# A change to a kernel

A Trainium2 kernel in raw Bass. Each change is traced through the code before it is run; then its result is given, and at the end why.

## The inputs

From the reference program:

~~~python
kernel_name = 'mk_conv_attn_hybrid_d2_conv_nhwc512_r2_d53e91'
~~~

The reference program's inputs, by name, type and shape:

~~~text
x: float32 [4, 32, 32, 256]
L0_conv_W_theta: float32 [256, 32]
L0_conv_b_theta: float32 [32]
L0_conv_W_phi: float32 [256, 32]
L0_conv_b_phi: float32 [32]
L0_conv_W_g: float32 [256, 32]
L0_conv_b_g: float32 [32]
L0_conv_W_out: float32 [32, 256]
L0_conv_b_out: float32 [256]
L1_attn_w_qkv: float32 [768, 256]
L1_attn_w_out: float32 [256, 256]
L1_attn_b_out: float32 [256]
L1_ffn_W_gate: float32 [256, 16]
L1_ffn_W1: float32 [16, 256, 512]
L1_ffn_W2: float32 [16, 512, 256]
~~~

## The kernel

This version passes the check below. Parts that the changes do not touch are left out, as marked.

~~~python
from contextlib import ExitStack
import concourse.bass as bass
from concourse import mybir
P = 128
ALU = mybir.AluOpType
ACT = mybir.ActivationFunctionType
AX = mybir.AxisListType
F32 = mybir.dt.float32
BF16 = mybir.dt.bfloat16
F32R = mybir.dt.float32r
I32 = mybir.dt.int32
U32 = mybir.dt.uint32
HEADS = 8
PINV_ITERS = 6
EPS_LN = 1e-5
HIGH_BITS = -4096
QUADS = 4
class Chain:
    def __init__(self, sem, per_pass=0):
        self.sem, self.per_pass, self.n = sem, per_pass, 0
    def link(self, eng, ins, i=None):
        self.n += 1
        ins.then_inc(self.sem, 1)
        eng.wait_ge(self.sem, self.n if i is None else i * self.per_pass + self.n)
    def close(self):
        assert self.n == self.per_pass, ("steps of a pass", self.n)
        self.n = 0
def conv_attn_nystrom_moe_kernel(
    nc, x, w_theta, b_theta, w_phi, b_phi, w_g, b_g, w_out0, b_out0, w_qkv, w_out1, b_out1, w_gate, w1, w2, out,
):
    B, HH, WW, D = x.shape
    N = HH * WW
    T = B * N
    NT = N // P
    TT = T // P
    KC = D // P
    F = w_theta.shape[1]
    HD = D // HEADS
    M = P
    RUN = N // M
    GH = P // HD
    NG = HEADS // GH
    E, _, H = w1.shape
    HC = H // P
    BLOCKS = 2 * T // P + E - 1
    COLS = BLOCKS + 1
    ROUNDS = BLOCKS // 4
    LAST = range(4 * ROUNDS, BLOCKS)
    NO_ROW = 4 * T
    HEAD_AT = [0, 1, 4, 5, 2, 3, 6, 7]
    PLACE = [HEAD_AT.index(h) for h in range(HEADS)]
    R2 = P // 2
    HALF = N // 2
# ... lines 54 to 57 left out
    rows_dram = nc.dram_tensor("rows_scratch", (T, D + 2), F32, kind="Internal").ap()
    with ExitStack() as ctx:
        def sb(name, shape, dt=F32):
            return ctx.enter_context(nc.sbuf_tensor(name, shape, dt))
        def sem(name):
            return ctx.enter_context(nc.semaphore(name))
        PS = ctx.enter_context(nc.psum_tensor("PS", [P, 8, 512], F32))
        ident = sb("ident", [P, P])
        stacked_ident = sb("stacked_ident", [P, HD])
        ones = sb("ones", [P, P])
        lower = sb("lower", [P, P])
        low = sb("low", [P, 5696])
        wT_qkv = low[:, 0:1536].rearrange("p (c n) -> p c n", c=KC)
        wT_out1 = low[:, 1536:2048].rearrange("p (c n) -> p c n", c=KC)
        w_tpg = low[:, 2048:2240].rearrange("p (c n) -> p c n", c=KC)
        xm = low[:, 2304:2560].rearrange("p (c m) -> p c m", c=KC)
        wo0_sb = low[:, 2560:2816]
        bias_col = sb("bias_col", [P, 1])
        bo0 = low[:, 2816:3072]
        bo1 = low[:, 3072:3328]
        wgate_sb = sb("wgate_sb", [P, KC, HD])
        wk_turned = sb("wk_turned", [P, KC, NG, P])
        q_lm_turned = sb("q_lm_turned", [P, NG, M])
        t2 = sb("t2", [P, NT, D])
        logits = sb("logits", [P, TT, E])
        arena = sb("arena", [P, 32 * 1024])
        xs = arena[:, 0:2048].rearrange("p (t d) -> p t d", d=D)
        xb = arena[:, 2048:4096].rearrange("p (t d) -> p t d", d=D)
        x1 = arena[:, 4096:6144].rearrange("p (t d) -> p t d", d=D)
        xn = arena[:, 6144:8192].rearrange("p (t d) -> p t d", d=D)
        xT = arena[:, 8192:10240].rearrange("p (c n) -> p c n", c=KC)
        theta_parts = sb("theta_parts", [P, N], F32R)
        phi_parts = sb("phi_parts", [P, N], F32R)
        uppers = arena[:, 10240:11264]
        tpgT = arena[:, 12288:13312]
        Pm = arena[:, 13312:15360].rearrange("p (b n) -> p b n", b=2)
        PT = arena[:, 15360:17408].rearrange("p (b n) -> p b n", b=2)
        qT = arena[:, 17408:19456].rearrange("p (c n) -> p c n", c=KC)
        kT = arena[:, 19456:21504].rearrange("p (c n) -> p c n", c=KC)
        x0T = arena[:, 30720:32768].rearrange("p (c n) -> p c n", c=KC)
        gateT = arena[:, 25600:25856]
        v = arena[:, 21504:23552].rearrange("p (t d) -> p t d", d=D)
        RX = arena[:, 23552:25600].rearrange("p (g h r m) -> p g h r m", g=NG, h=GH, r=2)
        AT = arena[:, 26624:27648].rearrange("p (g n) -> p g n", g=NG)
# ... lines 102 to 107 left out
        OT = low[:, 4864:5376].rearrange("p (b n) -> p b n", b=2)
# ... lines 109 to 118 left out
        BW = COLS
# ... lines 120 to 144 left out
        both = low[:, 1536:1792].bitcast(BF16)
        weighed = low[:, 1536:2560].rearrange("p (t k e) -> p t k e", k=2, e=E)
        probs = low[:, 2560:3072].rearrange("p (t e) -> p t e", e=E)
        ST = 4
# ... lines 149 to 171 left out
        tpg_loaded = sem("tpg_loaded")
# ... lines 173 to 186 left out
        x1_done = sem("x1_done")
        bulk_mm = sem("bulk_mm")
        bulk_dve = sem("bulk_dve")
        bulk_act = sem("bulk_act")
        tpg_mm = sem("tpg_mm")
        tpg_ready = sem("tpg_ready")
        uppers_ready = sem("uppers_ready")
        parts_dve = sem("parts_dve")
        parts_act = sem("parts_act")
        gt_mm = sem("gt_mm")
        g_ready = sem("g_ready")
        s_mm = sem("s_mm")
        s_max = sem("s_max")
        s_exp = sem("s_exp")
        t_mm = sem("t_mm")
# ... lines 202 to 258 left out
        def ahead(i, u, k):
            return not isinstance(i, int) or 4 * i + u + k < BLOCKS
# ... lines 261 to 266 left out
        PIECE_BANK = {n + 1: (7, 1)[n] if n < NG else (1, 6)[n % 2] for n in range(n_pieces)}
        piece_no = {pg: n + 1 for n, pg in enumerate(pieces)}
        BULK = 24
        FIRST = 4
        UNIT_BANK = dict(enumerate([6, 7, 4, 5, 2, 3, 6, 7, 0, 1, 4, 5, 2, 3, 0, 1, 4, 5, 6, 7, 4, 5, 4, 5]))
        UNIT_BANK.update({-4: 4, -3: 5, -2: 6, -1: 7})
        UNIT_PREV = {6: 0, 7: 1, 10: 2, 11: 3, 12: 4, 13: 5, 14: 8, 15: 9, 20: 16, 21: 17, 22: 20, 23: 21}
# ... lines 274 to 276 left out
        UNITS = 3 * NT
        RAW = 13312
        def s_banks(u):
            return 4 if NT <= u < 2 * NT else (4, 6)[u % 2]
        passed = {e: sem(f"passed_{e}") for e in ("pool", "pe", "dve", "sp", "act")}
        def apart(eng, name):
            eng.sem_inc(passed[name], 1)
        @block.gpsimd
        def _(pool):
# ... lines 286 to 303 left out
            def deviation(t, i):
                pool_steps.link(pool, pool.tensor_scalar(aggr[:, t, 2:3], aggr[:, t, 1:2], EPS_LN, None, ALU.add), i)
                return pool.tensor_tensor(aggr[:, t, 3:4], aggr[:, t, 2:3], minus_half[:], ALU.pow)
            def add_bias(j):
                pool.wait_ge(x_loaded, (j + 1) * 16)
                pool.tensor_tensor(xb, xs, bo0.unsqueeze(1).broadcast_to([P, NT, D]), ALU.add).then_inc(xb_ready, 1)
            add_bias(0)
            pool.wait_ge(prep_copied, 4)
# ... lines 312 to 316 left out
            with pool.Fori(0, B) as i:
                for t in range(NT + 1):
# ... lines 319 to 322 left out
                    if t >= 1:
                        pool.wait_ge(xn_ready, i * NT + t)
                        pool.tensor_tensor(x1[:, t - 1, :], x1[:, t - 1, :], bo1, ALU.add).then_inc(x1b_ready, 1)
                add_bias(i + 1)
                for t in range(NT):
# ... lines 328 to 338 left out
            def gather(n):
                pool.indirect_dma_start(xg[:, n % 4, :], None, rows_dram,
                                        bass.IndirectOffsetOnAxis(ap=token_of[:, n:n + 1], axis=0)).then_inc(xg_loaded[n % 4], 16)
            def add_rows(n):
                if n + 4 < BLOCKS:
                    pool.wait_ge(xt_mm, n + 1)
                    pool.wait_ge(parts_made, n + 1)
                    gather(n + 4)
                pool.wait_ge(y_copied, n + 3)
                pool.wait_ge(scatter_ok, n + 1)
                pool.indirect_dma_start(out_rows, bass.IndirectOffsetOnAxis(ap=row_of[:, n:n + 1], axis=0),
                                        y_sb[:, n % 4, :], None, bounds_check=T - 1, oob_is_err=False,
                                        compute_op=ALU.add).then_inc(y_stored[n % 4], 16)
            def scale_tiles(s, b, again):
                pool.wait_ge(hi_ready, s + 1)
                if again:
                    pool.wait_ge(sel_used, s - 1)
                apart(pool, "pool")
                tiles = tile_no[:].rearrange("p t k -> p (t k)")[:, bass.ds(s * (2 * ST), 2 * ST)]
                pool.tensor_tensor(hot_val[:, b, 1], hot_hi[:, b], tiles.unsqueeze(2).broadcast_to([P, 2 * ST, COLS]),
                                   ALU.mult).then_inc(tiles_scaled, 1)
# ... lines 360 to 370 left out
                add_rows(n)
        @block.sync
        def _(sp):
            load_x = lambda j: sp.dma_start(xs, x_dram.rearrange("p (b t) d -> b p t d", t=NT)[j]).then_inc(x_loaded, 16)
            load_x(0)
            c = lambda ap: ap.rearrange("(f o) -> f o", o=1)
            for k, (w, b) in enumerate(((w_theta, b_theta), (w_phi, b_phi), (w_g, b_g))):
                sp.dma_start(w_tpg[:, :, F * k:F * k + F], w.rearrange("(c p) f -> p c f", p=P)).then_inc(tpg_loaded, 16)
                sp.dma_start(bias_col[F * k:F * k + F, :], c(b)).then_inc(tpg_loaded, 16)
            sp.dma_start(arena[:, RAW:RAW + 6 * D].rearrange("p (r d) -> p r d", d=D),
                         w_qkv.rearrange("(r p) d -> p r d", p=P)).then_inc(raw_w_loaded, 16)
            sp.dma_start(arena[:, RAW + 6 * D:RAW + 8 * D].rearrange("p (r d) -> p r d", d=D),
                         w_out1.rearrange("(r p) d -> p r d", p=P)).then_inc(raw_w_loaded, 16)
            for dst, src in (
                *[(wo0_sb[F * j:F * j + F, :], w_out0) for j in range(QUADS)],
                (bo0, b_out0.partition_broadcast(P)), (bo1, b_out1.partition_broadcast(P)),
            ):
                sp.dma_start(dst, src).then_inc(weights_loaded, 16)
            sp.wait_ge(wgate_cleared, 1)
            sp.dma_start(wgate_sb[:, :, 0:E], w_gate.rearrange("(c p) e -> p c e", p=P)).then_inc(weights_loaded, 16)
            with sp.Fori(0, B - 1) as i:
                sp.wait_ge(x_loaded, (i + 1) * 16)
                sp.wait_ge(bulk_mm, i * BULK + FIRST)
                sp.wait_ge(xb_ready, i + 1)
                apart(sp, "sp")
                load_x(i + 1)
            sp.wait_ge(x_loaded, B * 16)
            sp.sem_inc(x_loaded, 16)
            sp.wait_ge(sample_done, B)
            sp.wait_ge(xn2_stored, 16 * B)
            def weights_in(e):
                sp.wait_ge(expert_dma[e % len(expert_dma)], 32 * (e // len(expert_dma) + 1))
                sp.sem_inc(experts_loaded, 1)
            for e in range(E):
                if e == 4:
                    sp.wait_ge(gates_made, 1)
                    sp.dma_start(rows_dram.rearrange("(t p) d -> p t d", p=P)[:, :, D:D + 2], gates[:]).then_inc(gates_stored, 16)
                loaded = expert_dma[e % len(expert_dma)]
                sp.dma_start(w1_sb.rearrange("p (e c h) -> p e c h", e=E, c=KC)[:, e],
                             w1.rearrange("e (c p) h -> p e c h", p=P)[:, e]).then_inc(loaded, 16)
                sp.dma_start(w2_sb.rearrange("p (e c d) -> p e c d", e=E, c=HC)[:, e],
                             w2.rearrange("e (c p) d -> p e c d", p=P)[:, e]).then_inc(loaded, 16)
                if e >= len(expert_dma) - 1:
                    weights_in(e - len(expert_dma) + 1)
            for e in range(E - len(expert_dma) + 1, E):
                weights_in(e)
            for n in range(4):
                if n >= 1:
                    sp.wait_ge(y_stored[n - 1], 16)
                sp.sem_inc(scatter_ok, 1)
            sp.wait_ge(release_ready, 1)
            with sp.Fori(4, BLOCKS) as n:
                landed = [sp.value_load(release[0:1, bass.ds(n, 1), u:u + 1].rearrange("p o u -> p (o u)"), min_val=16,
                                        max_val=16 * (ROUNDS + 1)) for u in range(4)]
                for u in range(4):
                    sp.wait_ge(y_stored[u], landed[u])
                sp.sem_inc(scatter_ok, 1)
            for u in range(4):
                sp.wait_ge(y_stored[u], 16 * (ROUNDS + (u < len(LAST))))
        def transposes(pe, dst_bank, srcs):
            for n, s in enumerate(srcs):
                mm = pe.transpose(PS[0:s.shape[1], dst_bank, n * P:n * P + s.shape[0]], s, ident[0:s.shape[0], 0:s.shape[0]])
            return mm
        @block.tensor
        def _(pe):
            pe.wait_ge(consts_ready, 1)
            i = 0
            def bulk_free(n):
                if n in UNIT_PREV:
                    last = UNIT_PREV[n]
                    pe.wait_ge(bulk_act if last % 2 else bulk_dve, (act_count if last % 2 else dve_count)(i, last))
            def bulk_done(n):
                pe.wait_ge(bulk_dve, dve_count(i, n))
                pe.wait_ge(bulk_act, act_count(i, n))
            def turn(n, src, half):
                for c in range(KC):
                    bulk_free(n + c)
                    srcs = [src[:, 4 * half + t, c * P:(c + 1) * P] for t in range(4)]
                    transposes(pe, UNIT_BANK[n + c], srcs).then_inc(bulk_mm, 1)
            def project(bank, w, m, half, src):
                for c in range(KC):
                    mm = pe.matmul(PS[0:m, bank, :], w[c], src[:, c, half * 512:half * 512 + 512],
                                   start=c == 0, stop=c == KC - 1)
                return mm
            def project_tpg(half):
                project(6 + half, [w_tpg[:, c, :] for c in range(KC)], 3 * F, half, x0T).then_inc(tpg_mm, 1)
            def turn_g(j):
                pe.wait_ge(tpg_ready, j * 2 + 2)
                apart(pe, "pe")
                for t in range(NT):
                    mm = pe.transpose(PS[:, 0, t * F:(t + 1) * F], tpgT[2 * F:3 * F, t * P:(t + 1) * P], ident[2 * F:3 * F, 2 * F:3 * F])
                mm.then_inc(gt_mm, 1)
            def parts_ready(j):
                pe.wait_ge(parts_dve, j * 2 + 2)
                pe.wait_ge(parts_act, j * 2 + 2)
            def scores(u, k):
                b = s_banks(u)
                if k == 0 and u == 2 * NT + 1:
                    pe.wait_ge(pinv_ev, (i + 1) * n_pieces)
                elif k == 0 and NT < u <= 2 * NT:
                    pe.wait_ge(s_exp, i * UNITS + u)
                elif k == 0 and u >= 2:
                    pe.wait_ge(s_exp, i * UNITS + u - 1)
                if u < NT:
                    mm = pe.matmul(PS[:, b + k, :], theta_parts[:, u * P:(u + 1) * P], phi_parts[:, k * 512:(k + 1) * 512],
                                   start=True, stop=True)
                elif u < 2 * NT:
                    g, j = divmod(u - NT, GH)
                    row = HD * ((j + 2 * k) % GH)
                    mm = pe.matmul(PS[:, b + k, :], (q_lm, q_lm_turned)[k][row:row + HD, g, :],
                                   kT[row:row + HD, g, k * 512:(k + 1) * 512], start=True, stop=True, tile_position=(row, 0))
                else:
                    t = u - 2 * NT
                    for a in range(2):
                        rows = slice(R2 * a, R2 * a + R2)
                        mm = pe.matmul(PS[:, b + a, k * D:(k + 1) * D], qT[rows, k, t * P:(t + 1) * P],
                                       kl_bd[rows, k, a * D:(a + 1) * D], start=True, stop=True, tile_position=(R2 * a, 0))
                if k == 1:
                    mm.then_inc(s_mm, 1)
            pe.wait_ge(x_loaded, 16)
            turn(-4, xs, 0)
            turn(-2, xs, 1)
            bulk_done(-1)
            pe.wait_ge(tpg_loaded, 16 * 6)
            for half in range(2):
                project_tpg(half)
            pe.wait_ge(raw_w_loaded, 32)
            raw = arena[:, RAW:RAW + 8 * D].rearrange("p (r d) -> p r d", d=D)
            for n in range(4):
                srcs = [raw[:, r, c * P:(c + 1) * P] for r in (2 * n, 2 * n + 1) for c in range(KC)]
                transposes(pe, n, srcs).then_inc(prep_mm, 1)
            pe.wait_ge(padded, 1)
            parts_ready(0)
            for k in range(2):
                scores(0, k)
            pe.wait_ge(prep_copied, 4)
            turn_g(0)
            pe.wait_ge(weights_loaded, 16 * 7)
            pe.wait_ge(wk_ready, 4)
            with pe.Fori(0, B) as i:
                def copied(u):
                    pe.wait_ge(t_act, i * UNITS + u + 1)
                def turn_probs(u, k):
                    if k == 0:
                        pe.wait_ge(s_exp, i * UNITS + u + 1)
                        if u >= 1:
                            copied(u - 1)
                    mm = transposes(pe, 2 + k, [Pm[:, u % 2, (4 * k + n) * P:(4 * k + n + 1) * P] for n in range(4)])
                    if k == 1:
                        mm.then_inc(t_mm, 1)
                def turn_inverses(t):
                    pe.wait_ge(inv_ready, i * NT + t + 1)
                    if t == 0:
                        pe.wait_ge(pr_used, i * UNITS + 2 * NT)
                    else:
                        pe.wait_ge(ot_ready, i * UNITS + 2 * NT + t)
                    for g in range(NG):
                        for j in range(QUADS):
                            h = g * GH + j
                            mm = pe.matmul(PS[HD * j:HD * j + HD, 0, g * P:(g + 1) * P], head_inv[:, t % 2, PLACE[h]:PLACE[h] + 1].broadcast_to([P, HD]),
                                           ident[:], start=True, stop=True, tile_position=(0, HD * j))
                    mm.then_inc(inv_mm, 1)
# ... lines 533 to 554 left out
                def finish(u):
# ... lines 556 to 566 left out
                    mm.then_inc(pr_mm, 1)
                def qk(n, r, half):
                    bulk_free(n)
                    w = [wk_turned[:, c, r - KC, :] if half and r >= KC else wT_qkv[:, c, r * P:(r + 1) * P] for c in range(KC)]
                    project(UNIT_BANK[n], w, P, half, xT).then_inc(bulk_mm, 1)
                for k in range(2):
                    scores(1, k)
# ... lines 574 to 607 left out
                def value_rows(n):
                    bulk_free(n)
                    for t2 in range(2):
                        t = 2 * (n - 12) + t2
                        for c in range(KC):
                            mm = pe.matmul(PS[:, UNIT_BANK[n], t2 * D:(t2 + 1) * D], xT[:, c, t * P:(t + 1) * P],
                                           wT_qkv[:, c, 2 * D:3 * D], start=c == 0, stop=c == KC - 1)
                    mm.then_inc(bulk_mm, 1)
# ... lines 616 to 673 left out
                def head_values(hs):
                    pe.wait_ge(pr_used, i * UNITS + NT + hs[-1] + 1)
                    for h in hs:
                        n = PLACE[h]
                        mm = pe.matmul(PS[:, 1, n * HD:(n + 1) * HD], RX[:, n // GH, n % GH, 1, :], W_sb[:, h, :],
                                       start=True, stop=True)
                    return mm
# ... lines 681 to 713 left out
                def gate():
                    for c in range(KC):
                        for j in range(QUADS):
                            mm = pe.matmul(PS[HD * j:HD * j + HD, 3, 0:D], wgate_sb[:, c, :], xT[:, c, j * D:(j + 1) * D],
                                           start=c == 0, stop=c == KC - 1, tile_position=(0, HD * j))
                    mm.then_inc(gate_mm, 1)
                pe.wait_ge(xn2_ready, (i + 1) * NT)
                turn(22, xn, 1)
                turn_g(i + 1)
                bulk_done(23)
                gate()
                parts_ready(i + 1)
                for k in range(2):
                    scores(0, k)
                pe.wait_ge(gate_ready, i + 1)
                apart(pe, "pe")
                transposes(pe, 1, [gateT[:, b * P:(b + 1) * P] for b in range(2)]).then_inc(gate_mm, 1)
            pe.wait_ge(hot_ready, 1)
            pe.matmul(PS[:, 0, :], lower_h[:], both, start=True, stop=True)
            pe.matmul(PS[:, 1, :], ones_h[:], both, start=True, stop=True).then_inc(rank_mm, 1)
            def place(s, b, first=False):
                pe.wait_ge(sel_ready, s + 1)
                pe.wait_ge(rows_scaled, s + 1)
                pe.wait_ge(tiles_scaled, s + 1)
                for j in range(2 * ST):
                    mm = pe.matmul(PS[:, 2, 0:2 * COLS], hot_lo[:, b, j, :], hot_val[:, b, :, j, :],
                                   start=first and j == 0, stop=False, skip_group_check=True)
                mm.then_inc(sel_used, 1)
# ... lines 742 to 748 left out
            def turn_rows(b, r, p):
                pe.wait_ge(xg_loaded[b], 16 * (r + 1))
                transposes(pe, p, [xg[:, b, c * P:(c + 1) * P] for c in range(KC)]).then_inc(xt_mm, 1)
            def hidden(n, p, again):
                pe.wait_ge(xgT_ready, n + 1)
                pe.wait_ge(w1_staged, n + 1)
                if again:
                    pe.wait_ge(gelu_done, n - 1)
                for hc in range(HC):
                    for c in range(KC):
                        mm = pe.matmul(PS[:, 2 + p, hc * P:(hc + 1) * P], w1_now[:, p, c * H + hc * P:c * H + (hc + 1) * P],
                                       xgT[:, p, c, :], start=c == 0, stop=c == KC - 1)
                mm.then_inc(h_mm, 1)
            def rows_out(n, p, e):
                pe.wait_ge(gelu_done, n + 1)
                pe.wait_ge(y_copied, n + 1)
                for c in range(HC):
                    mm = pe.matmul(PS[:, 6 + p, 0:D], hT[:, p, c, :], w2_sb[:, bass.ds(e * (HC * D) + c * D, D)],
                                   start=c == 0, stop=c == HC - 1)
                mm.then_inc(y_mm, 1)
            def expert_block(i, u, again=True):
                p = u % 2
                n = i * 4 + u
                if ahead(i, u, 1):
                    hidden(n + 1, 1 - p, again or u >= 1)
                if ahead(i, u, 2):
                    turn_rows((u + 2) % 4, i + (u + 2) // 4, p)
                rows_out(n, p, expert(n))
# ... lines 777 to 783 left out
                    expert_block(i, u)
            for u in range(len(LAST)):
                expert_block(ROUNDS, u)
        @block.scalar
        def _(act):
            act.wait_ge(padded, 1)
            act.wait_ge(tpg_loaded, 16 * 6)
            i = 0
            def bulk(n, dst, scale=1.0):
                act.wait_ge(bulk_mm, mm_count(i, n))
                act.activation(dst, PS[:, UNIT_BANK[n], :], ACT.Identity, scale=scale).then_inc(bulk_act, 1)
            def tpg_out(j, half):
                act.wait_ge(tpg_mm, j * 2 + half + 1)
                act.activation(tpgT[0:3 * F, half * 512:half * 512 + 512], PS[0:3 * F, 6 + half, :], ACT.Identity,
                               bias=bias_col[0:3 * F, :]).then_inc(tpg_ready, 1)
            def parts(j, half):
                cols = slice(half * 512, half * 512 + 512)
                act.wait_ge(uppers_ready, j * 2 + half + 1)
                act.copy(theta_parts[0:F, cols], uppers[0:F, cols])
                act.copy(theta_parts[F:2 * F, cols], uppers[0:F, cols])
                act.copy(phi_parts[0:F, cols], uppers[F:2 * F, cols])
                act.copy(phi_parts[2 * F:3 * F, cols], uppers[F:2 * F, cols]).then_inc(parts_act, 1)
            bulk(-3, x0T[:, 1, 0:512])
            bulk(-1, x0T[:, 1, 512:1024])
            for half in range(2):
                tpg_out(0, half)
            for half in range(2):
                parts(0, half)
            with act.Fori(0, B) as i:
                def exponentials(u):
                    act.wait_ge(s_max, i * UNITS + u + 1)
                    if u >= 2:
                        act.wait_ge(t_mm, i * UNITS + u - 1)
                    src = PS[:, s_banks(u):s_banks(u) + 2, :].rearrange("p b n -> p (b n)")
                    if u < 2 * NT:
                        if u == NT:
                            act.wait_ge(pr_used, i * UNITS + NT)
                        act.activation(Pm[:, u % 2, :], src, ACT.Exp, bias=neg_max[:, u % 2, 0:1],
                                       accum_out=row_sum[:, u % NT:u % NT + 1]).then_inc(s_exp, 1)
                    else:
                        for h in range(HEADS):
                            o = h * M
                            ins = act.activation(Pm[:, u % 2, o:o + M], src[:, o:o + M], ACT.Exp, bias=neg_max[:, u % 2, h:h + 1],
                                                 accum_out=head_sum[:, u % 2, h:h + 1])
                        ins.then_inc(s_exp, 1)
                def turned(u):
                    act.wait_ge(t_mm, i * UNITS + u + 1)
                    if u >= 2:
                        act.wait_ge(pv_mm, i * UNITS + u - 1)
                    act.copy(PT[:, u % 2, :], PS[:, 2:4, :].rearrange("p b n -> p (b n)")).then_inc(t_act, 1)
                exponentials(0)
                for s in range(NT):
# ... lines 836 to 853 left out
                for s in range(NT):
# ... lines 855 to 857 left out
                    if s == NT - 1:
                        bulk(17, x0T[:, 1, 0:512])
                bulk(19, xT[:, 1, 0:512])
                bulk(21, x0T[:, 1, 512:1024])
                for half in range(2):
                    tpg_out(i + 1, half)
                parts(i + 1, 0)
                bulk(23, xT[:, 1, 512:1024])
                parts(i + 1, 1)
            act.wait_ge(probs_in, 1)
            act.activation(probs, probs, ACT.Exp)
            act.activation(gates[:], gates[:], ACT.Exp).then_inc(probs_exp, 1)
            def scale_rows(s, b, again):
                act.wait_ge(hi_ready, s + 1)
                if again:
                    act.wait_ge(sel_used, s - 1)
                for k in range(2):
                    ins = act.activation(hot_val[:, b, 0, k::2, :], hot_hi[:, b, k::2, :], ACT.Copy, scale=row_no[:, k:k + 1])
                ins.then_inc(rows_scaled, 1)
            for b in range(2):
                scale_rows(b, b, False)
# ... lines 879 to 882 left out
            def stage_w1(n, p, again):
                e = act.value_load(expert_of[0:1, bass.ds(n, 1)], min_val=0, max_val=E - 1)
                act.wait_ge(experts_loaded, e + 1)
                if again:
                    act.wait_ge(h_mm, n - 1)
                apart(act, "act")
                act.copy(w1_now[:, p, :], w1_sb[:, bass.ds(e * (KC * H), KC * H)]).then_inc(w1_staged, 1)
            def gelu(i, u, again=True):
                p = u % 2
                n = i * 4 + u
                act.wait_ge(h_mm, n + 1)
                if again or u >= 2:
                    act.wait_ge(y_mm, n - 1)
                apart(act, "act")
                act.activation(hT[:, p].rearrange("p c n -> p (c n)"), PS[:, 2 + p, :], ACT.Gelu).then_inc(gelu_done, 1)
                if ahead(i, u, 2):
                    stage_w1(n + 2, p, True)
# ... lines 900 to 909 left out
        def _(dve):
# ... lines 911 to 925 left out
            i = 0
            def bulk(n, dst, scale=None):
                dve.wait_ge(bulk_mm, mm_count(i, n))
                src = PS[:, UNIT_BANK[n], :]
                if scale is not None:
                    cp = dve.tensor_scalar(dst, src, scale, None, ALU.mult)
                else:
                    cp = dve.tensor_copy(dst, src)
                cp.then_inc(bulk_dve, 1)
            def maxima(u, pass_no=None):
                dve.wait_ge(s_mm, (i if pass_no is None else pass_no) * UNITS + u + 1)
                if u >= 2:
                    dve.wait_ge(s_exp, i * UNITS + u - 1)
                src = PS[:, s_banks(u):s_banks(u) + 2, :].rearrange("p b n -> p (b n)")
                dst = neg_max[:, u % 2, 0:1]
                if u >= 2 * NT:
                    src, dst = src.rearrange("p (h m) -> p h m", m=M), neg_max[:, u % 2, :]
                dve.tensor_reduce(dst, src, AX.X, ALU.max, negate=True).then_inc(s_max, 1)
            def parts(j, half):
                cols = slice(half * 512, half * 512 + 512)
                dve.wait_ge(tpg_ready, j * 2 + half + 1)
                dve.tensor_scalar(uppers[0:2 * F, cols].bitcast(I32), tpgT[0:2 * F, cols].bitcast(I32), HIGH_BITS, None,
                                  ALU.bitwise_and).then_inc(uppers_ready, 1)
                dve.wait_ge(uppers_ready, j * 2 + half + 1)
                for dst, quarters, rows in ((theta_parts, (2, 3), slice(0, F)), (phi_parts, (1, 3), slice(F, 2 * F))):
                    for q in quarters:
                        ins = dve.tensor_tensor(dst[F * q:F * q + F, cols], tpgT[rows, cols], uppers[rows, cols], ALU.subtract)
                ins.then_inc(parts_dve, 1)
            def g_out(j):
                dve.wait_ge(gt_mm, j + 1)
                dve.tensor_copy(misc[:, 0, :], PS[:, 0, 0:NT * F]).then_inc(g_ready, 1)
            bulk(-4, x0T[:, 0, 0:512])
            bulk(-2, x0T[:, 0, 512:1024])
            for half in range(2):
                parts(0, half)
            maxima(0)
            for n in range(4):
                dve.wait_ge(prep_mm, n + 1)
                for r in (2 * n, 2 * n + 1):
                    src = PS[:, n, (r % 2) * D:(r % 2 + 1) * D].rearrange("p (c m) -> p c m", c=KC)
                    dst = wT_qkv[:, :, r * P:(r + 1) * P] if r < 6 else wT_out1[:, :, (r - 6) * P:(r - 5) * P]
                    cp = dve.tensor_copy(dst, src)
                cp.then_inc(prep_copied, 1)
            g_out(0)
            with dve.Fori(0, B) as i:
                link = lambda ins: dve_steps.link(dve, ins, i)
                def inverses(t):
                    u = 2 * NT + t
                    dve.wait_ge(s_exp, i * UNITS + u + 1)
                    if t >= 2:
                        dve.wait_ge(inv_mm, i * NT + t - 1)
                    dve.reciprocal(head_inv[:, t % 2, :], head_sum[:, u % 2, :]).then_inc(inv_ready, 1)
                def inverses_turned(t):
                    dve.wait_ge(inv_mm, i * NT + t + 1)
                    dve.tensor_copy(inv_T[:, t % 2, :], PS[:, 0, 0:D]).then_inc(inv_copied, 1)
                def out_t(u):
                    dve.wait_ge(pv_mm, i * UNITS + u + 1)
                    if u >= 2:
                        dve.wait_ge(pr_mm, i * UNITS + u - 1)
                    if u < 2 * NT:
                        dve.tensor_copy(OT[:, u % 2, 0:P], PS[:, 0, 0:P]).then_inc(ot_ready, 1)
                    else:
                        dve.wait_ge(inv_copied, i * NT + u - 2 * NT + 1)
                        dve.tensor_tensor(OT[:, u % 2, :], PS[:, 0, 256:512], inv_T[:, u % 2, :], ALU.mult).then_inc(ot_ready, 1)
                def moments(row, t, done):
                    link(dve.bn_stats(stats[:, 0:6], row))
                    apart(dve, "dve")
                    dve.bn_aggr(aggr[:, t, 0:2], stats[:, 0:6]).then_inc(done, 1)
                def norm(row, t):
                    return dve.tensor_scalar(xn[:, t, :], row, aggr[:, t, 0:1], aggr[:, t, 3:4], ALU.subtract, ALU.mult)
                def t2_row(t):
                    return t2[:, t, :]
                def norm0(t):
                    dve.wait_ge(dev_ready, i * NT + t + 1)
                    norm(x1[:, t, :], t).then_inc(xn_ready, 1)
                def norm1(t):
                    dve.wait_ge(dev2_ready, i * NT + t + 1)
                    norm(t2_row(t), t).then_inc(xn2_ready, 1)
                def rows0(t):
                    u = t
                    link(dve.reciprocal(row_inv[:, t:t + 1], row_sum[:, t:t + 1]))
                    dve.wait_ge(pr_mm, i * UNITS + u + 1)
                    dve.scalar_tensor_tensor(x1[:, t, :], PS[:, 1, 0:D], row_inv[:, t:t + 1], xb[:, t, :],
                                             ALU.mult, ALU.add).then_inc(pr_used, 1)
                    dve.wait_ge(pr_used, i * UNITS + u + 1)
                    moments(x1[:, t, :], t, x1_done)
                def rows1(t):
                    u = 2 * NT + t
                    dve.wait_ge(pr_mm, i * UNITS + u + 1)
                    dve.wait_ge(x1b_ready, i * NT + t + 1)
                    dve.tensor_tensor(t2_row(t), PS[:, 1, 0:D], x1[:, t, :], ALU.add).then_inc(pr_used, 1)
                    dve.wait_ge(pr_used, i * UNITS + u + 1)
                    apart(dve, "dve")
                    moments(t2_row(t), t, x2_done)
# ... lines 1020 to 1041 left out
                for c in range(KC):
                    ins = dve.tensor_reduce(xm[:, c, :], xT[:, c, :].rearrange("p (m r) -> p m r", r=RUN), AX.X, ALU.add)
                ins.then_inc(xm_ready, 1)
                bulk(8, qT[:, 0, 512:1024], scale=HD ** -0.5)
                bulk(10, kT[:, 0, 512:1024])
# ... lines 1047 to 1051 left out
                for a in range(2):
                    dve.tensor_scalar(q_lm_turned[R2 * (1 - a):R2 * (2 - a)].rearrange("p g m -> p (g m)"),
                                      PS[R2 * a:R2 * (a + 1), 6, 0:NG * M], HD ** -0.5 / RUN, None, ALU.mult)
                dve.tensor_scalar(q_lm.rearrange("p g m -> p (g m)"), PS[:, 6, 0:NG * M], HD ** -0.5 / RUN, None, ALU.mult).then_inc(lm_ready, 1)
                scale_c = small[:, 8:16]
                heads = lambda ap: ap.rearrange("p (h m) -> p h m", m=M)
                spread = lambda ap: ap.unsqueeze(2).broadcast_to([P, GH, M])
                for g in range(NG):
                    bank = heads(PS[:, PIECE_BANK[g + 1], :])
                    dve.wait_ge(pinv_mm, i * n_pieces + g + 1)
                    link(dve.tensor_reduce(small[:, 16 + 4 * g:20 + 4 * g], bank, AX.X, ALU.max, negate=True))
                    dve.tensor_tensor(RX[:, g, :, 1, :], bank, spread(small[:, 16 + 4 * g:20 + 4 * g]), ALU.add).then_inc(pinv_in, 1)
                bulk(12, v[:, 0:2, :].rearrange("p t d -> p (t d)"))
                maxima(NT)
# ... lines 1066 to 1072 left out
                def inverse_piece(p, g, pair):
                    k = piece_no[(p, g, pair)]
                    dve.wait_ge(pinv_mm, i * n_pieces + k)
                    done = lambda ins: ins.then_inc(pinv_ev, 1)
                    A, bank = RX[:, g, :, 1, :], PS[:, PIECE_BANK[k], :]
                    if p == "transpose":
# ... lines 1079 to 1098 left out
                for s in range(NT + 2):
# ... lines 1100 to 1102 left out
                    if s >= 2:
                        h = s - 2
                        link(dve.reciprocal(row_inv[:, h:h + 1], row_sum[:, h:h + 1]))
                        dve.wait_ge(pr_mm, i * UNITS + NT + h + 1)
                        dve.tensor_scalar(W_sb[:, h, :], PS[:, 0, 256:256 + HD], row_inv[:, h:h + 1], None, ALU.mult).then_inc(pr_used, 1)
                    mine = slot_pieces.get(s, [])
                    for piece in mine[0:1]:
# ... lines 1110 to 1118 left out
                for s in range(NT + 3):
# ... lines 1120 to 1133 left out
                    if s == NT:
                        bulk(18, xT[:, 0, 0:512])
                        bulk(20, x0T[:, 0, 512:1024])
                    if s + 2 < NT:
                        maxima(2 * NT + s + 2)
                    if 1 <= s <= NT:
                        out_t(2 * NT + s - 1)
                norm1(NT - 1)
                parts(i + 1, 0)
                bulk(22, xT[:, 0, 512:1024])
                parts(i + 1, 1)
                g_out(i + 1)
                dve.wait_ge(gate_mm, 2 * i + 1)
                dve.tensor_copy(gateT, PS[:, 3, 0:D]).then_inc(gate_ready, 1)
                maxima(0, i + 1)
                dve.wait_ge(gate_mm, 2 * i + 2)
                for b in range(2):
# ... lines 1151 to 1160 left out
            dve.tensor_tensor(gates[:], top[:, :, 0:2], spread(top[:, :, 0], 2), ALU.subtract)
            dve.tensor_tensor(probs, logits[:], spread(top[:, :, 0], E), ALU.subtract).then_inc(probs_in, 1)
            for t in range(TT):
                ins = dve.max_index(out=top_i[:, t, :], in_max=top[:, t, :], in_values=logits[:, t, :])
# ... lines 1165 to 1168 left out
            by_t = lambda ap: ap.rearrange("p (t e) -> p t e", e=E)
            dve.tensor_tensor(by_t(both), oh[:, :, 0, :], oh[:, :, 1, :], ALU.add).then_inc(hot_ready, 1)
            dve.wait_ge(probs_exp, 1)
            link(dve.tensor_reduce(prob_sum[:, 0, :], probs, AX.X, ALU.add))
# ... lines 1173 to 1197 left out
            def select(s, b, again):
                mine = bass.ds(s * (2 * ST), 2 * ST)
                row_of_all = lambda ap, n: ap[:].unsqueeze(1).broadcast_to([P, 2 * ST, n])
                if again:
                    dve.wait_ge(rows_scaled, s - 1)
                    dve.wait_ge(tiles_scaled, s - 1)
                    dve.wait_ge(sel_used, s - 1)
                dve.tensor_tensor(hot_hi[:, b], row_of_all(iota_hi, COLS), spread(pos_hi[:, mine], COLS),
                                  ALU.is_equal).then_inc(hi_ready, 1)
                dve.tensor_tensor(hot_lo[:, b], row_of_all(iota_lo, P), spread(pos_lo[:, mine], P), ALU.is_equal).then_inc(sel_ready, 1)
# ... lines 1208 to 1220 left out
            link(dve.tensor_scalar(slot[:, 1, :], slot[:, 0, :], 0.0, float(NO_ROW), ALU.is_equal, ALU.mult))
            dve.tensor_scalar(token_of[:], slot_i[:], 1, None, ALU.logical_shift_right).then_inc(tokens_ready, 1)
            link(dve.tensor_scalar(pick_i[:], slot_i[:], 1, None, ALU.bitwise_and))
            link(dve.tensor_copy(slot[:, 3, :], token_of[:]))
# ... lines 1225 to 1230 left out
            def first_blocks():
                e = slot[:, 2, :]
                link(dve.memset(first_of[:, 0, 0:1], 0.0))
                link(dve.tensor_tensor(first_of[:, 0, 1:BW], e[:, 1:BW], e[:, 0:BW - 1], ALU.not_equal))
                link(dve.tensor_tensor(first_of[:, 0, :], first_of[:, 0, :], block_no[:], ALU.mult))
                link(dve.tensor_tensor_scan(first_of[:, 1, :], first_of[:, 0, :], zero_col[:].broadcast_to([P, BW]), 4.0, ALU.max, ALU.add))
                for u in range(4):
                    ins = dve.tensor_scalar(release[:, :, u], first_of[:, 1, :], float(3 - u), None, ALU.add)
                link(ins)
                dve.tensor_scalar(release[:], release[:], 2, 4, ALU.logical_shift_right, ALU.logical_shift_left).then_inc(release_ready, 1)
            def rows_turned(n, p, u):
                dve.wait_ge(xt_mm, n + 1)
                dve.tensor_tensor(gate_parts[:, u, :], xg[:, u, D:D + 2],
                                  pick_of[:, bass.ds(n, 1), :].rearrange("p o k -> p (o k)"), ALU.mult).then_inc(parts_made, 1)
                dve.tensor_copy(xgT[:, p].rearrange("p c n -> p (c n)"), PS[:, p, 0:D]).then_inc(xgT_ready, 1)
                dve.wait_ge(parts_made, n + 1)
                dve.tensor_tensor(slot_gate[:, u:u + 1], gate_parts[:, u, 0:1], gate_parts[:, u, 1:2], ALU.add).then_inc(gate_picked, 1)
            rows_turned(0, 0, 0)
            rows_turned(1, 1, 1)
            first_blocks()
            def rows_weighed(i, u, again):
                n, p = i * 4 + u, u % 2
                if ahead(i, u, 2):
                    rows_turned(n + 2, p, (u + 2) % 4)
                dve.wait_ge(gate_picked, n + 1)
                dve.wait_ge(y_mm, n + 1)
                if again:
                    dve.wait_ge(y_stored[u], i * 16)
                dve.tensor_scalar(y_sb[:, u, :], PS[:, 6 + p, 0:D], slot_gate[:, u:u + 1], None, ALU.mult).then_inc(y_copied, 1)
            for u in range(4):
                rows_weighed(0, u, False)
# ... lines 1262 to 1266 left out
_INS = ['x', 'L0_conv_W_theta', 'L0_conv_b_theta', 'L0_conv_W_phi', 'L0_conv_b_phi', 'L0_conv_W_g', 'L0_conv_b_g',
        'L0_conv_W_out', 'L0_conv_b_out', 'L1_attn_w_qkv', 'L1_attn_w_out', 'L1_attn_b_out', 'L1_ffn_W_gate',
        'L1_ffn_W1', 'L1_ffn_W2']
_OUTS = [((4, 32, 32, 256), 'float32')]
def kernel(**inputs):
# ... lines 1272 to 1277 left out
    for name in _INS:
        a = _np.ascontiguousarray(inputs[name])
        arrays[f"in_{name}_dram"] = a
        args.append(nc.dram_tensor(f"in_{name}_dram", a.shape, _mybir.dt.from_np(a.dtype), kind="ExternalInput").ap())
    for i, (shape, dtype) in enumerate(_OUTS):
        dt = _mybir.dt.from_np(_np.dtype(dtype))
        args.append(nc.dram_tensor(f"out_{i}_dram", shape, dt, kind="ExternalOutput").ap())
# ... lines 1285 to 1288 left out
~~~

## The check

Each version is built for the chip and then run in the instruction-level simulator with its race detector on. The run must end, and the outputs must be finite and agree with the reference within bounds. A version can fail by a data race, a semaphore race, a deadlock, NaN or inf, wrong values, a read of memory that it has not written, or a refusal by the build. The simulator fills memory that was never written with NaN and refuses most reads of bytes that still belong to an earlier tile.

## Change 1, to the kernel above

~~~diff
--- before.py
+++ after.py
@@ -13,7 +13,6 @@
 HEADS = 8
 PINV_ITERS = 6
 EPS_LN = 1e-5
-HIGH_BITS = -4096
 QUADS = 4
 class Chain:
     def __init__(self, sem, per_pass=0):
@@ -69,7 +68,7 @@
         low = sb("low", [P, 5696])
         wT_qkv = low[:, 0:1536].rearrange("p (c n) -> p c n", c=KC)
         wT_out1 = low[:, 1536:2048].rearrange("p (c n) -> p c n", c=KC)
-        w_tpg = low[:, 2048:2240].rearrange("p (c n) -> p c n", c=KC)
+        w_tpg = low[:, 2048:2304].rearrange("p (c n) -> p c n", c=KC)
         xm = low[:, 2304:2560].rearrange("p (c m) -> p c m", c=KC)
         wo0_sb = low[:, 2560:2816]
         bias_col = sb("bias_col", [P, 1])
@@ -86,9 +85,7 @@
         x1 = arena[:, 4096:6144].rearrange("p (t d) -> p t d", d=D)
         xn = arena[:, 6144:8192].rearrange("p (t d) -> p t d", d=D)
         xT = arena[:, 8192:10240].rearrange("p (c n) -> p c n", c=KC)
-        theta_parts = sb("theta_parts", [P, N], F32R)
-        phi_parts = sb("phi_parts", [P, N], F32R)
-        uppers = arena[:, 10240:11264]
+        phi = arena[0:2 * F, 10240:10240 + HALF]
         tpgT = arena[:, 12288:13312]
         Pm = arena[:, 13312:15360].rearrange("p (b n) -> p b n", b=2)
         PT = arena[:, 15360:17408].rearrange("p (b n) -> p b n", b=2)
@@ -190,9 +187,7 @@
         bulk_act = sem("bulk_act")
         tpg_mm = sem("tpg_mm")
         tpg_ready = sem("tpg_ready")
-        uppers_ready = sem("uppers_ready")
-        parts_dve = sem("parts_dve")
-        parts_act = sem("parts_act")
+        phi_ready = sem("phi_ready")
         gt_mm = sem("gt_mm")
         g_ready = sem("g_ready")
         s_mm = sem("s_mm")
@@ -374,7 +369,7 @@
             load_x = lambda j: sp.dma_start(xs, x_dram.rearrange("p (b t) d -> b p t d", t=NT)[j]).then_inc(x_loaded, 16)
             load_x(0)
             c = lambda ap: ap.rearrange("(f o) -> f o", o=1)
-            for k, (w, b) in enumerate(((w_theta, b_theta), (w_phi, b_phi), (w_g, b_g))):
+            for k, (w, b) in enumerate(((w_theta, b_theta), (w_theta, b_theta), (w_phi, b_phi), (w_g, b_g))):
                 sp.dma_start(w_tpg[:, :, F * k:F * k + F], w.rearrange("(c p) f -> p c f", p=P)).then_inc(tpg_loaded, 16)
                 sp.dma_start(bias_col[F * k:F * k + F, :], c(b)).then_inc(tpg_loaded, 16)
             sp.dma_start(arena[:, RAW:RAW + 6 * D].rearrange("p (r d) -> p r d", d=D),
@@ -453,16 +448,16 @@
                                    start=c == 0, stop=c == KC - 1)
                 return mm
             def project_tpg(half):
-                project(6 + half, [w_tpg[:, c, :] for c in range(KC)], 3 * F, half, x0T).then_inc(tpg_mm, 1)
+                project(6 + half, [w_tpg[:, c, :] for c in range(KC)], P, half, x0T).then_inc(tpg_mm, 1)
             def turn_g(j):
                 pe.wait_ge(tpg_ready, j * 2 + 2)
                 apart(pe, "pe")
                 for t in range(NT):
-                    mm = pe.transpose(PS[:, 0, t * F:(t + 1) * F], tpgT[2 * F:3 * F, t * P:(t + 1) * P], ident[2 * F:3 * F, 2 * F:3 * F])
+                    mm = pe.transpose(PS[:, 0, t * F:(t + 1) * F], tpgT[3 * F:4 * F, t * P:(t + 1) * P], ident[3 * F:4 * F, 3 * F:4 * F])
                 mm.then_inc(gt_mm, 1)
-            def parts_ready(j):
-                pe.wait_ge(parts_dve, j * 2 + 2)
-                pe.wait_ge(parts_act, j * 2 + 2)
+            def phi_in(j):
+                pe.wait_ge(tpg_ready, j * 2 + 2)
+                pe.wait_ge(phi_ready, j * 2 + 2)
             def scores(u, k):
                 b = s_banks(u)
                 if k == 0 and u == 2 * NT + 1:
@@ -472,8 +467,9 @@
                 elif k == 0 and u >= 2:
                     pe.wait_ge(s_exp, i * UNITS + u - 1)
                 if u < NT:
-                    mm = pe.matmul(PS[:, b + k, :], theta_parts[:, u * P:(u + 1) * P], phi_parts[:, k * 512:(k + 1) * 512],
-                                   start=True, stop=True)
+                    rows = slice(F * k, F * k + F)
+                    mm = pe.matmul(PS[:, b + k, :], tpgT[rows, u * P:(u + 1) * P], phi[rows, :], start=True, stop=True,
+                                   tile_position=(F * k, 0))
                 elif u < 2 * NT:
                     g, j = divmod(u - NT, GH)
                     row = HD * ((j + 2 * k) % GH)
@@ -491,7 +487,7 @@
             turn(-4, xs, 0)
             turn(-2, xs, 1)
             bulk_done(-1)
-            pe.wait_ge(tpg_loaded, 16 * 6)
+            pe.wait_ge(tpg_loaded, 16 * 8)
             for half in range(2):
                 project_tpg(half)
             pe.wait_ge(raw_w_loaded, 32)
@@ -500,7 +496,7 @@
                 srcs = [raw[:, r, c * P:(c + 1) * P] for r in (2 * n, 2 * n + 1) for c in range(KC)]
                 transposes(pe, n, srcs).then_inc(prep_mm, 1)
             pe.wait_ge(padded, 1)
-            parts_ready(0)
+            phi_in(0)
             for k in range(2):
                 scores(0, k)
             pe.wait_ge(prep_copied, 4)
@@ -722,7 +718,7 @@
                 turn_g(i + 1)
                 bulk_done(23)
                 gate()
-                parts_ready(i + 1)
+                phi_in(i + 1)
                 for k in range(2):
                     scores(0, k)
                 pe.wait_ge(gate_ready, i + 1)
@@ -787,28 +783,19 @@
         @block.scalar
         def _(act):
             act.wait_ge(padded, 1)
-            act.wait_ge(tpg_loaded, 16 * 6)
+            act.wait_ge(tpg_loaded, 16 * 8)
             i = 0
             def bulk(n, dst, scale=1.0):
                 act.wait_ge(bulk_mm, mm_count(i, n))
                 act.activation(dst, PS[:, UNIT_BANK[n], :], ACT.Identity, scale=scale).then_inc(bulk_act, 1)
             def tpg_out(j, half):
                 act.wait_ge(tpg_mm, j * 2 + half + 1)
-                act.activation(tpgT[0:3 * F, half * 512:half * 512 + 512], PS[0:3 * F, 6 + half, :], ACT.Identity,
-                               bias=bias_col[0:3 * F, :]).then_inc(tpg_ready, 1)
-            def parts(j, half):
-                cols = slice(half * 512, half * 512 + 512)
-                act.wait_ge(uppers_ready, j * 2 + half + 1)
-                act.copy(theta_parts[0:F, cols], uppers[0:F, cols])
-                act.copy(theta_parts[F:2 * F, cols], uppers[0:F, cols])
-                act.copy(phi_parts[0:F, cols], uppers[F:2 * F, cols])
-                act.copy(phi_parts[2 * F:3 * F, cols], uppers[F:2 * F, cols]).then_inc(parts_act, 1)
+                act.activation(tpgT[:, half * 512:half * 512 + 512], PS[:, 6 + half, :], ACT.Identity,
+                               bias=bias_col[:]).then_inc(tpg_ready, 1)
             bulk(-3, x0T[:, 1, 0:512])
             bulk(-1, x0T[:, 1, 512:1024])
             for half in range(2):
                 tpg_out(0, half)
-            for half in range(2):
-                parts(0, half)
             with act.Fori(0, B) as i:
                 def exponentials(u):
                     act.wait_ge(s_max, i * UNITS + u + 1)
@@ -861,9 +848,7 @@
                 bulk(21, x0T[:, 1, 512:1024])
                 for half in range(2):
                     tpg_out(i + 1, half)
-                parts(i + 1, 0)
                 bulk(23, xT[:, 1, 512:1024])
-                parts(i + 1, 1)
             act.wait_ge(probs_in, 1)
             act.activation(probs, probs, ACT.Exp)
             act.activation(gates[:], gates[:], ACT.Exp).then_inc(probs_exp, 1)
@@ -941,23 +926,19 @@
                 if u >= 2 * NT:
                     src, dst = src.rearrange("p (h m) -> p h m", m=M), neg_max[:, u % 2, :]
                 dve.tensor_reduce(dst, src, AX.X, ALU.max, negate=True).then_inc(s_max, 1)
-            def parts(j, half):
-                cols = slice(half * 512, half * 512 + 512)
-                dve.wait_ge(tpg_ready, j * 2 + half + 1)
-                dve.tensor_scalar(uppers[0:2 * F, cols].bitcast(I32), tpgT[0:2 * F, cols].bitcast(I32), HIGH_BITS, None,
-                                  ALU.bitwise_and).then_inc(uppers_ready, 1)
-                dve.wait_ge(uppers_ready, j * 2 + half + 1)
-                for dst, quarters, rows in ((theta_parts, (2, 3), slice(0, F)), (phi_parts, (1, 3), slice(F, 2 * F))):
-                    for q in quarters:
-                        ins = dve.tensor_tensor(dst[F * q:F * q + F, cols], tpgT[rows, cols], uppers[rows, cols], ALU.subtract)
-                ins.then_inc(parts_dve, 1)
+            def phi_out(j, half):
+                dve.wait_ge(tpg_mm, j * 2 + half + 1)
+                apart(dve, "dve")
+                dve.tensor_scalar(phi[F * half:F * half + F, :], PS[2 * F:3 * F, 6 + half, :], bias_col[2 * F:3 * F, :], None,
+                                  ALU.add).then_inc(phi_ready, 1)
             def g_out(j):
                 dve.wait_ge(gt_mm, j + 1)
                 dve.tensor_copy(misc[:, 0, :], PS[:, 0, 0:NT * F]).then_inc(g_ready, 1)
             bulk(-4, x0T[:, 0, 0:512])
             bulk(-2, x0T[:, 0, 512:1024])
+            dve.wait_ge(tpg_loaded, 16 * 8)
             for half in range(2):
-                parts(0, half)
+                phi_out(0, half)
             maxima(0)
             for n in range(4):
                 dve.wait_ge(prep_mm, n + 1)
@@ -1139,9 +1120,9 @@
                     if 1 <= s <= NT:
                         out_t(2 * NT + s - 1)
                 norm1(NT - 1)
-                parts(i + 1, 0)
+                phi_out(i + 1, 0)
                 bulk(22, xT[:, 0, 512:1024])
-                parts(i + 1, 1)
+                phi_out(i + 1, 1)
                 g_out(i + 1)
                 dve.wait_ge(gate_mm, 2 * i + 1)
                 dve.tensor_copy(gateT, PS[:, 3, 0:D]).then_inc(gate_ready, 1)
~~~

### Trace

1. Hunks in order.
   - `HIGH_BITS` is deleted.
   - `w_tpg` grows from 192 to 256 columns of `low`.
   - `theta_parts`, `phi_parts` and `uppers` go. `phi` becomes `arena[0:2F, 10240:10240+HALF]`.
   - Semaphores `uppers_ready`, `parts_dve`, `parts_act` go; `phi_ready` arrives.
   - SP loads theta twice, then phi and g: eight DMAs on `tpg_loaded`.
   - `project_tpg` writes 128 rows of banks 6 and 7. `turn_g` reads rows 3F:4F.
   - `parts_ready` becomes `phi_in`. `scores` for u < NT uses tpgT and phi with row tiles.
   - ACT `tpg_out` covers 128 partitions; ACT `parts` goes.
   - DVE `parts` becomes `phi_out`, reading PSUM banks 6 and 7.

2. Sizes. The old `w_tpg` has 192 = KC·3F columns with KC = 2, so F = 32 and 4F = 128. The new range 2048:2304 gives 128 columns per c and ends exactly where `xm = low[:, 2304:2560]` starts. For k = 0..3 the DMAs fill columns 32k to 32k+31 and the matching rows of `bias_col`, so all 256 columns and 128 bias rows have a writer. SBUF use shrinks by the two [P, N] tensors.

3. Loads against waits. Eight DMAs of 16 make 128. PE and ACT wait `16 * 8`, and DVE gains `dve.wait_ge(tpg_loaded, 16 * 8)` before its first `bias_col` read. Is a shared count unsafe? The Trainium skill's DMA page warns that a partial count does not tell which transfer has landed. Here the wait is for the complete total of the only eight increments, so everything has landed.

4. Row meaning. After projection, tpgT rows 0:32 and 32:64 both hold theta, 64:96 phi, 96:128 g. `turn_g` reads 96:128 with `ident[3F:4F, 3F:4F]`, a 32×32 identity block, and writes 8·32 = 256 columns of bank 0, as before. Start partition 96 is among the starts 0/32/64/96 the TensorE page lists. How the builder infers a tile position for an unannotated transpose at 96 is not printed.

5. `phi_out(j, half)`. `phi[F*half:F*half+F, :]` takes PS rows 64:96 of bank 6+half plus `bias_col[64:96]`. With N = 1024, HALF = 512, so phi row group 0 holds keys 0..511 and group 1 holds 512..1023. Operands are one PSUM tensor, one pointer scalar starting at the same partition, and an SBUF output starting in another quadrant. `q_lm_turned` writes are also partition-shifted from PSUM by DVE, so the shift is no new form. The operands are legal for VectorE.

6. `scores(u, k)`, u < NT. k = 0: stationary `tpgT[0:32, u*128:...]`, moving `phi[0:32, :]`, bank b. k = 1: rows 32:64, bank b+1, `tile_position=(32, 0)`. Each contracts 32 features: theta rows against one half of the keys. The old form summed upper and lower parts, (U+L)·(U+L), which equals the full product; fp32 gives the same value within rounding. Could two row tiles collide in one bank? For u = 0 they hit banks 4 and 5, for u = 1 banks 6 and 7, for u = 7 again 6 and 7. k always selects the next bank, so a pair never shares one. `s_mm` is on k = 1, and matmuls complete in program order.

7. Waits lost with `parts_ready`. `phi_in(j)` waits `tpg_ready >= 2j+2` and `phi_ready >= 2j+2`. Prologue: both ACT halves and both DVE halves give 2 and 2. At i = 0's end, j = 1 needs 4 and 4: `tpg_out(1, 0..1)` and `phi_out(1, 0..1)` supply them. At i = B-1, j = B needs 2B+2, and both loops still run those calls. Both semaphores have one producer engine each, so no semaphore race appears.

8. Bank reuse. Now two readers drain banks 6 and 7. Next PE writer of those banks is `scores(1, k)` in the following pass, which has no wait of its own (u = 1). `phi_in` stands before `scores(0)`, and covers both ACT's read and DVE's read. Units 22 and 23 use banks 4 and 5, and `turn_g` bank 0, the gate banks 3 and 1. No PE overwrite slips in.

9. Lifetime of tpgT and phi. They now stay live until `scores(NT-1)`. tpgT is next written by `tpg_out(i+1)`, behind `tpg_mm`, which PE raises after that pass's scores; TensorE completes in order. phi is next written by `phi_out(i+1)`, behind the same `tpg_mm`. In the printed arena map nothing else covers 10240:10752 or 12288:13312 (xT ends at 10240, Pm and RAW start at 13312). The names on lines 102 to 107 are not printed.

10. Deadlock check. `phi_out(i+1, 0)` waits `tpg_mm`, where the old `parts` waited `tpg_ready`, itself behind `tpg_mm`; the new wait is weaker. It follows `norm1(NT-1)`, which feeds PE's `turn(22)`. `bulk(22)` precedes `phi_out(i+1, 1)`, and `turn(22)` needs nothing from `phi_ready`. ACT's `bulk(23)` likewise waits only on PE. `phi_in` comes after those. No cycle is found.

11. Do ACT and DVE meet in a bank? `tpg_out(j, half)` reads `PS[:, 6 + half, :]` and `phi_out(j, half)` reads `PS[2F:3F, 6 + half, :]`, both released by the same `tpg_mm` count, nothing ordering one after the other. The PSUM page of the Trainium skill says such pairs on one bank and quadrant collide on silicon, reads against reads included. So a chip hazard exists in quadrant 2. As a memory race in the simulator it is two reads: neither changes the bytes, and both deliver the same values in any order. Whether the race detector reports reads against reads is not settled by the printed lines, so this stays open.

12. Stale names. No printed line still uses `uppers`, `theta_parts`, `HIGH_BITS` or the three removed semaphores. `I32` remains defined. `padded` is still awaited.

13. Weighing. Values, counts, lifetimes and ordering of every write against its readers close. The riskiest new access is the DVE read of banks 6 and 7 beside ACT's read; against PE's next write it is closed by `pe.wait_ge(phi_ready, j * 2 + 2)`, and against ACT it is a read beside a read. The forecast is a pass, with a reported bank conflict as the main alternative.

Verdict before the run: it passes the check (chance of passing: 68 in 100).

### Result

The version failed with a data race.

~~~text
PsumBankConflict: PSUM bank conflict (core 0): DVE READ(PS) and the earlier Activation READ(PS) both use PSUM bank 6, partitions 64-95, and nothing orders them: the earlier instruction is Activation instruction #3 and engine DVE is only synchronized with Activation instructions through #2.
Prior Instruction I-3262 : ACT Activation wait:S[tpg_mm]>=1 out=[dt.float32@arena_set+12288:[[32768, 128], [1, 512]]] in=[dt.float32@PS_set+3072:[[4096, 128], [1, 512]], dt.float32@bias_col_set:[[1, 128], [1, 1]], 1, 0] func=ActivationFunctionType.Identity  update:S[tpg_ready]++1
Current Instruction I-3936 : DVE TensorScalarPtr out=[dt.float32@arena_set+10240:[[32768, 32], [1, 512]]] in=[dt.float32@PS_set+265216:[[4096, 32], [1, 512]], dt.float32@bias_col_set+64:[[1, 32], [1, 1]]] op0=AluOpType.add reverse0=False op1=AluOpType.bypass reverse1=False apply_transpose=False is_tensor_scalar_addr=False is_scalar_tensor_tensor=False is_tensor_tensor_scan=False negate_second_output=False  update:S[phi_ready]++1
~~~

## Trying a fix

Step 11 found it: Activation #3, `tpg_out(0, 0)`, and DVE `phi_out(0, 0)` share bank 6, partitions 64-95, while DVE knows Activation only through #2. One repair is to order these reads; waiting on `tpg_ready` in `phi_out` does so for both halves and every pass.

~~~diff
--- before.py
+++ after.py
@@ -928,5 +928,5 @@
                 dve.tensor_reduce(dst, src, AX.X, ALU.max, negate=True).then_inc(s_max, 1)
             def phi_out(j, half):
-                dve.wait_ge(tpg_mm, j * 2 + half + 1)
+                dve.wait_ge(tpg_ready, j * 2 + half + 1)
                 apart(dve, "dve")
                 dve.tensor_scalar(phi[F * half:F * half + F, :], PS[2 * F:3 * F, 6 + half, :], bias_col[2 * F:3 * F, :], None,
~~~

`tpg_ready` rises when ACT's read of bank 6 or 7 completes, and that read itself waited for `tpg_mm`, so DVE stays behind the projection too. The removed `parts` waited for the same counts at the same places, so no new cycle is expected. A pass is likely; the remaining risk is a left-out tenant of the arena columns that `phi` and `tpgT` now occupy for longer, which the first stop could have hidden. Chance of passing: 86 in 100.

The patched version passed the check.

The run confirms that a wait on `tpg_ready` orders the two reads of both banks; the patched version was not run on a chip. The patch cures the fault. It gives up the overlap of `phi_out` with the same half's `tpg_out`, and keeps the change otherwise. A wait on `phi_ready` in `tpg_out` would be another place to set the order; no run tested it.

## Why change 1 failed

The PSUM page of the Trainium skill gives the rule: two engines may not access one bank and 32-partition quadrant at once, reads against reads included. It reports `PSUM_COLLISION` and wrong data for such reads, so the values on a chip can be wrong too. Before the change, DVE `parts` waited on `tpg_ready` and read `tpgT` in SBUF, so it neither read these banks nor ran beside the `tpg_out` of the same half.

The trace in hindsight. Step 11 found the exact pair and the rule, then weighed it as harmless in the simulator: "neither changes the bytes, and both deliver the same values in any order". It left open whether the detector reports reads against reads. The check applies the rule to them, and step 13 still counted "a read beside a read" towards a pass.

Step 10 held the other half of the evidence. It noted that the wait on `tpg_ready` had become a wait on `tpg_mm`, and called it only "weaker". The patched version restores that wait. The lost order could be seen before the run in the two `wait_ge(tpg_mm, j * 2 + half + 1)` lines.

Step 9 says that PE raises the in-loop `tpg_mm` "after that pass's scores". The in-loop calls of `project_tpg` are not printed, so that order was assumed.

To carry over. When a change lets two engines access PSUM, reads and writes alike, compare bank and 32-partition quadrant of the two accesses; if they meet, at whatever columns, find the waits that order one engine after the other. Two readers that both wait on the same matmul are not ordered by that.
